# A change to a kernel

A Trainium2 kernel in raw Bass. Each change is traced through the code before it is run; then its result is given, and at the end why.

## The inputs

From the reference program:

~~~python
kernel_name = 'mk_flamingo_gated_d2_seqx_r4_0aa5ad'
~~~

The reference program's inputs, by name, type and shape:

~~~text
x: float32 [16, 128, 256]
ctx_1024: float32 [16, 128, 256]
mask_BxS2_bf0: bool [16, 128]
mask_BxSxS2_ik0: int32 [16, 128, 128]
g_xattn: float32 [2]
g_ffn: float32 [2]
L0_xattn_Wq: float32 [256, 256]
L0_xattn_bq: float32 [256]
L0_xattn_Wk: float32 [256, 256]
L0_xattn_bk: float32 [256]
L0_xattn_Wv: float32 [256, 256]
L0_xattn_bv: float32 [256]
L0_ffn_router_w1: float32 [256, 128]
L0_ffn_router_w2: float32 [128, 16]
L0_ffn_w1: float32 [16, 256, 512]
L0_ffn_w2: float32 [16, 256, 512]
L0_ffn_w3: float32 [16, 512, 256]
L1_xattn_w_q: float32 [256, 256]
L1_xattn_w_k: float32 [256, 256]
L1_xattn_w_v: float32 [256, 256]
L1_xattn_w_o: float32 [256, 256]
L1_xattn_b_o: float32 [256]
L1_ffn_router_w: float32 [256, 32]
L1_ffn_w_gate: float32 [32, 256, 192]
L1_ffn_w_up: float32 [32, 256, 192]
L1_ffn_w_down: float32 [32, 192, 256]
L1_ffn_sh_gate: float32 [256, 512]
L1_ffn_sh_up: float32 [256, 512]
L1_ffn_sh_down: float32 [512, 256]
L1_ffn_sh_gate_w: float32 [256, 1]
~~~

## The kernel

This version passes the check below. Parts that the changes do not touch are left out, as marked.

~~~python
import concourse.bass as bass
from concourse import mybir
from contextlib import ExitStack
ACT = mybir.ActivationFunctionType
ALU = mybir.AluOpType
AX_X = mybir.AxisListType.X
F32 = mybir.dt.float32
BF16 = mybir.dt.bfloat16
F32R = mybir.dt.float32r
I32 = mybir.dt.int32
U8 = mybir.dt.uint8
U32 = mybir.dt.uint32
B, S, D = 16, 128, 256
# ... lines 14 to 26 left out
class Resident:
    def __init__(self, nc, ctx):
        def sb(name, shape, dt=F32):
            return ctx.enter_context(nc.sbuf_tensor(name, shape, dt))
        self.X = sb("X", [128, B, D])
        self.ident = sb("ident", [128, 128])
# ... lines 33 to 43 left out
        self.banks = [ctx.enter_context(nc.psum_tensor(f"bank{i}", [128, 512], F32)) for i in range(8)]
# ... lines 45 to 78 left out
def attention0_phase(nc, r, a, rows, shares, w_raw, raw_in, xtok, xn_dram, x_dram):
# ... lines 80 to 86 left out
    S_BANKS, PT_BANKS, OT = r.banks[0:4], r.banks[4:6], r.banks[7]
    KV, LOW, HIGH = r.banks[6], r.banks[6][:, 0:D], r.banks[6][:, D:2 * D]
# ... lines 89 to 91 left out
    UNIT_BANKS = (r.banks[0], r.banks[1], r.banks[2], r.banks[3], r.banks[6], r.banks[5])
# ... lines 93 to 96 left out
    with ExitStack() as ctx:
        def sb(name, shape, dt=F32):
            return ctx.enter_context(nc.sbuf_tensor("b0_" + name, shape, dt))
        def sem(name):
            return ctx.enter_context(nc.semaphore("b0_" + name))
# ... lines 102 to 117 left out
        P = [sb(f"P{n}", [128, NJ, NG, S]) for n in range(2)]
# ... lines 119 to 129 left out
        hid = P[0][:, :, :, :].rearrange("p j g s -> p (j g s)")
# ... lines 131 to 143 left out
        XK, HID, LOGITS = (r.banks[0:2], r.banks[2:4]), (r.banks[6], r.banks[5]), (r.banks[7], r.banks[4])
        TURNED = r.banks[0:2]
# ... lines 146 to 225 left out
        def _(pool):
# ... lines 227 to 256 left out
            for t in (r.ident, r.ident_bf):
                nc.gpsimd.memset(t[:, :], 0.0).then_inc(zeroed, 1)
            pool.wait_ge(zeroed, 2)
            for t in (r.ident, r.ident_bf):
# ... lines 261 to 269 left out
            nc.gpsimd.tensor_copy(own_cols[:, :, :].rearrange("p o (j n) -> p o j n", j=STRIPS),
                                  r.ident[:, :].rearrange("p (j o n) -> p o j n", j=STRIPS, o=2)).then_inc(own_made, 1)
# ... lines 272 to 303 left out
        def _(pe):
            def rows_and_queries(t):
                if t >= -2:
                    pe.wait_ge(v_sb, t + 3)
                if t + 3 < B:
                    pe.wait_ge(xb_sb, t + 4)
                    for k in range(KD):
                        last = nc.tensor.transpose(LOW[:, k * S:(k + 1) * S], xb[(t + 3) % 2][:, k * 128:(k + 1) * 128],
                                                   r.ident[:, :])
# ... lines 313 to 345 left out
            def turn_p(b, j):
# ... lines 347 to 352 left out
                for g in range(NG):
                    last = nc.tensor.transpose(pt_bank(b, j + 1)[:, g * S:(g + 1) * S], P[b % 2][:, j, g, :], r.ident[:, :])
# ... lines 355 to 365 left out
            def turn_back(b):
                pe.wait_ge(osT_sb, b + 1)
                pe.wait_ge(pt_sb, NJ * b + 3)
                for j in range(NJ):
                    last = nc.tensor.transpose(pt_bank(b + 1, 0)[:, j * S:(j + 1) * S], osT[:, j, :], r.ident[:, :])
                last.then_inc(o_ps, 1)
            def turn_group(g):
# ... lines 373 to 378 left out
                for k in range(KD):
                    for n in range(NB):
                        last = nc.tensor.transpose(XK[g % 2][k][:, n * S:(n + 1) * S],
                                                   XN[:, g * NB + n, k * 128:(k + 1) * 128], r.ident[:, :])
# ... lines 383 to 394 left out
            def logits(g):
# ... lines 396 to 398 left out
                for n in range(NB):
                    b = g * NB + n
                    at_col = PAD - (b % HB) * E0
                    last = nc.tensor.matmul(LOGITS[b // HB][:, 0:S], w2[:, at_col:at_col + 128], hid[:, b * S:(b + 1) * S],
# ... lines 403 to 464 left out
            nc.tensor.transpose(TURNED[0][:, 0:128], atf[:, :, :].rearrange("p h c -> p (h c)"), r.ident[:, :]
# ... lines 466 to 469 left out
            nc.tensor.transpose(TURNED[1][:, 0:128], share[:, :, :].rearrange("p h c -> p (h c)"), r.ident[:, :]
                                ).then_inc(turned_ps, 1)
        @block.scalar
        def _(act):
# ... lines 474 to 484 left out
            def take_p(b, j):
# ... lines 486 to 488 left out
                nc.scalar.copy(pT[j % 2][:, :, :].rearrange("p g s -> p (g s)"), pt_bank(b, j + 1)[:, :]).then_inc(pt_sb, 1)
            def take_sums(b):
# ... lines 491 to 493 left out
                nc.scalar.copy(osT[:, :, :].rearrange("p j s -> p (j s)"), OT[:, :]).then_inc(osT_sb, 1)
# ... lines 495 to 500 left out
            for whole, parts in ((wkv, wkv_parts), (wq, wq_parts)):
                nc.scalar.copy(parts[0][:, :, :], whole[:, :, :]).then_inc(w_hi, 1)
# ... lines 503 to 507 left out
            def take_group(g):
                act.wait_ge(xt_ps, g + 1)
                nc.scalar.copy(rT[:, 1, g * NB * S:(g + 1) * NB * S], XK[g % 2][1][:, :]).then_inc(xt1_sb, 1)
            def silu(g):
                act.wait_ge(h_ps, g + 1)
                nc.scalar.activation(hid[:, g * NB * S:(g + 1) * NB * S], HID[g % 2][:, :], ACT.Silu).then_inc(h_sb, 1)
            def take_unit(u):
                act.wait_ge(unit_ps, u + 1)
                if u < NKEYS:
                    g, half = u // 2, u % 2
                    nc.scalar.copy(r.kT[:, half, g * CG:(g + 1) * CG, :].rearrange("p b s -> p (b s)"), unit_bank(u)[:, :]
                                   ).then_inc(unit_sb, 1)
                else:
# ... lines 521 to 523 left out
                    nc.scalar.copy(r.V[:, n:n + 2, :].rearrange("p b d -> p (b d)"), unit_bank(u)[:, :]).then_inc(unit_sb, 1)
# ... lines 525 to 768 left out
class Attention1Inputs:
# ... lines 770 to 772 left out
    def __init__(self, nc, ctx):
        def sb(name, shape, dt=F32):
            return ctx.enter_context(nc.sbuf_tensor("b1_" + name, shape, dt))
# ... lines 776 to 799 left out
def attention1_phase(nc, r, a, early, w_raw, shared_in, x_dram, wgu, wgu_in):
    NJ, NG, NC, HP = STRIPS, 4, early.NC, 32
    S_BANKS, PT_BANKS, OT = r.banks[0:4], r.banks[4:6], r.banks[7]
    LOW, HIGH = r.banks[6][:, 0:D], r.banks[6][:, D:2 * D]
# ... lines 804 to 815 left out
    with ExitStack() as ctx:
        def sb(name, shape, dt=F32):
            return ctx.enter_context(nc.sbuf_tensor("b1_" + name, shape, dt))
        def sem(name):
            return ctx.enter_context(nc.semaphore("b1_" + name))
# ... lines 821 to 829 left out
        P = [late[:, n * NJ * NG * S:(n + 1) * NJ * NG * S].rearrange("p (j g s) -> p j g s", j=NJ, g=NG) for n in range(2)]
# ... lines 831 to 901 left out
        def _(pe):
            def next_values(u):
                for n in range(2):
                    b = 2 * u + n
                    for k in range(KD):
                        first = (b % 4 * KD + k) * S
                        last = nc.tensor.matmul(r.banks[u][:, n * D:(n + 1) * D], w_raw[b // 4][:, first:first + S], wv[:, k, :],
                                                start=k == 0, stop=k == KD - 1)
                last.then_inc(unit_ps, 1)
            def turn_rows(t):
# ... lines 912 to 922 left out
                for out, x in rows:
                    for k in range(KD):
                        last = nc.tensor.transpose(out[:, k * S:(k + 1) * S], x[:, k * 128:(k + 1) * 128], r.ident[:, :])
# ... lines 926 to 956 left out
            def turn_p(b, j):
# ... lines 958 to 963 left out
                for g in range(NG):
                    last = nc.tensor.transpose(pt_bank(b, TURN_USE[j])[:, g * S:(g + 1) * S], P[b % 2][:, j, g, :], r.ident[:, :])
# ... lines 966 to 979 left out
            def turn_back(b):
                pe.wait_ge(osT_sb, b + 1)
                pe.wait_ge(pt3_sb, b + 1)
                for j in range(NJ):
                    last = nc.tensor.transpose(pt_bank(b + 1, BACK_USE)[:, j * S:(j + 1) * S], osT[:, j, :], r.ident[:, :])
# ... lines 985 to 1024 left out
        def _(act):
# ... lines 1026 to 1031 left out
            def take_p(b, j):
# ... lines 1033 to 1035 left out
                nc.scalar.copy(pT[j % 2][:, :, :].rearrange("p g s -> p (g s)"), pt_bank(b, TURN_USE[j])[:, :]).then_inc(pt_sb, 1)
# ... lines 1037 to 1039 left out
            def take_values(u):
                act.wait_ge(unit_ps, u + 1)
                n = EARLY_V + 2 * u
                nc.scalar.copy(r.V[:, n:n + 2, :].rearrange("p b d -> p (b d)"), r.banks[u][:, :]).then_inc(unit_sb, 1)
# ... lines 1044 to 1065 left out
        def _(dve):
# ... lines 1067 to 1074 left out
            def take_turned(t):
                dve.wait_ge(turned_ps, t + 4)
                part = slice(0 if t + 3 < B else 1, 2 if t >= 1 else 1)
                nc.vector.tensor_copy(turned[t % 2][:, part, :, :].rearrange("p o k s -> p (o k s)"),
                                      r.banks[6][:, part.start * D:part.stop * D]).then_inc(turned_sb, 1)
# ... lines 1080 to 1170 left out
def experts0_phase(nc, r, a, rows, shares, w_raw, raw_in, xtok, xn_dram, x_dram, early):
    NH, NQ, NF = 2, 8, 2 * KF0
    SLOTS = 4 * 128
# ... lines 1174 to 1176 left out
    with ExitStack() as ctx:
        def sb(name, shape, dt=F32):
            return ctx.enter_context(nc.sbuf_tensor("e0_" + name, shape, dt))
        def sem(name):
            return ctx.enter_context(nc.semaphore("e0_" + name))
# ... lines 1182 to 1186 left out
        hid = [sb(f"hid{n}", [128, SLOTS]) for n in range(2)]
# ... lines 1188 to 1194 left out
        XK, G_BANK, U_BANK, EO = r.banks[0:2], r.banks[2:4], r.banks[4:6], r.banks[6:8]
# ... lines 1196 to 1230 left out
        def _(pe):
            def turn_over(e, h):
                pe.wait_ge(tok_in[h], e * 64 + 64)
                pe.wait_ge(xg_sb, e * 2 * NH + 2 * h + A_XG)
                for k in range(KD):
                    for n in range(4):
                        last = nc.tensor.transpose(XK[k][:, n * 128:(n + 1) * 128], xtok[h * 4 + n][:, k * 128:(k + 1) * 128],
                                                   r.ident[:, :])
# ... lines 1239 to 1283 left out
        def _(act):
            for s, ahead in ((sg_sb, A_SG), (hid_sb, A_HID), (y_sb, A_Y), (xg_sb, A_XG), (eo_ps, A_EO)):
                act.sem_inc(s, ahead)
            def split_weights(e, v, n, more=True):
# ... lines 1288 to 1290 left out
                nc.scalar.copy(w_parts[v][n][0][:, :], w_raw[n][:, :]).then_inc(w_hi, 1)
            def split_tokens(e, v, h):
                act.wait_ge(xt_ps, e * NH + h + 1)
                for k in range(KD):
                    nc.scalar.copy(xg[v][0][:, k, h * SLOTS:(h + 1) * SLOTS], XK[k][:, :]).then_inc(xg_hi, 1)
            def turn(i, first_turn, last_turn):
                for v in range(2):
                    e = i * 2 + v
                    more = not (last_turn and v == 1)
                    for f in range(NF):
# ... lines 1301 to 1304 left out
                        nc.scalar.copy(hidden[0][:, f, :], hid[f % 2][:, :]).then_inc(hi_sb, 1)
# ... lines 1306 to 1327 left out
        def _(dve):
# ... lines 1329 to 1338 left out
            def turn(i, first_turn, last_turn):
                for v in range(2):
                    e = i * 2 + v
                    more = not (last_turn and v == 1)
                    for f in range(NF):
# ... lines 1344 to 1348 left out
                        nc.vector.tensor_tensor(hid[f % 2][:, :], sg[f % 2][:, :], U_BANK[f % 2][:, :], ALU.mult
                                                ).then_inc(hid_sb, 1)
                        dve.wait_ge(hi_sb, n + 1)
                        nc.vector.tensor_tensor(hidden[1][:, f, :], hid[f % 2][:, :], hidden[0][:, f, :].bitcast(F32),
# ... lines 1353 to 1366 left out
FT = F1 // 3
KFS = FS // 128
TT, PT = 64, 128
PAIRS = -(-(B * S * TOPK + E1 * (TT - 1)) // PT)
def routing1_phase(nc, r, a, pair, w_raw, spare, shared_in, wgu, wgu_in, w4, tile_expert, tile_rows, tile_dest, xn_dram, xt, x_in):
# ... lines 1372 to 1374 left out
    with ExitStack() as ctx:
        def sb(name, shape, dt=F32):
            return ctx.enter_context(nc.sbuf_tensor("d1_" + name, shape, dt))
        def sem(name):
            return ctx.enter_context(nc.semaphore("d1_" + name))
# ... lines 1380 to 1393 left out
        ex, expert, member, totals, mine, before = (
            table_bf[:, 2 * n * B * E1:2 * (n + 1) * B * E1].bitcast(F32).rearrange("p (b e) -> p b e", b=B) for n in range(6))
# ... lines 1396 to 1407 left out
        earlier = sb("earlier", [128, 128], BF16)
# ... lines 1409 to 1422 left out
        places = sb("places", [128, PT])
# ... lines 1424 to 1441 left out
        XK, LOG = (r.banks[0:2], r.banks[2:4]), r.banks[4:8]
        G_BANK, U_BANK, Y = r.banks[0:2], r.banks[2:4], r.banks[6:8]
        BEFORE, TOTALS = r.banks[4], r.banks[5]
        MAP, TE = r.banks[4], r.banks[5]
# ... lines 1446 to 1458 left out
        def _(pool):
# ... lines 1460 to 1464 left out
            iota(places[:, :], [[1, PT]])
# ... lines 1466 to 1504 left out
        def _(pe):
            def turn_over(t):
# ... lines 1507 to 1510 left out
                for k in range(KD):
                    for n in range(NB):
                        last = nc.tensor.transpose(XK[t % 2][k][:, n * S:(n + 1) * S], xn[t][:, n, k * 128:(k + 1) * 128],
                                                   r.ident[:, :])
# ... lines 1515 to 1532 left out
            def down(i, between=None):
                pe.wait_ge(hid_sb, (i + 1) * KFS)
                for n in range(NB):
                    if i > 0 and n % 2 == 0:
                        pe.wait_ge(y_sb, (i - 1) * NB + n + 2)
                    for f in range(KFS):
                        last = nc.tensor.matmul(Y[n // 2][:, n % 2 * D:(n % 2 + 1) * D], hidden[i % 2][:, f, n * S:(n + 1) * S], wd[:, f, :],
# ... lines 1540 to 1575 left out
            def name_experts(f):
                if f == 0:
                    pe.wait_ge(te_sb, 1)
                    for u in range(2):
                        last = nc.tensor.matmul(TE[0:1, u * 128:(u + 1) * 128], te[:, u:u + 1], r.ident[:, :], start=True, stop=True)
# ... lines 1581 to 1591 left out
        def _(act):
            for t in range(NT):
                act.wait_ge(xt_ps, t + 1)
                nc.scalar.copy(xT[:, 1, t * NB * S:(t + 1) * NB * S], XK[t % 2][1][:, :]).then_inc(xt1_sb, 1)
# ... lines 1596 to 1598 left out
            for m in range(NT * KFS):
# ... lines 1600 to 1604 left out
                nc.scalar.copy(us[m % 2][:, :], U_BANK[m % 2][:, :]).then_inc(us_sb, 1)
        @block.vector
        def _(dve):
# ... lines 1608 to 1611 left out
            def added(i):
                for n in range(NB):
# ... lines 1614 to 1616 left out
                    nc.vector.scalar_tensor_tensor(out=r.X[:, b, :], in0=Y[n // 2][:, n % 2 * D:(n % 2 + 1) * D],
# ... lines 1618 to 1628 left out
            def mark_tile(n):
# ... lines 1630 to 1641 left out
                if n % 2 == 0:
                    nc.vector.tensor_tensor(
                        at_place[n % NMAP], places[:, :].rearrange("p (o n) -> p o n", o=1).broadcast_to((128, UNITS, PT)),
                        place_of[:, :, :].rearrange("p b (k o) -> p (b k) o", o=1)[:, part, :].broadcast_to((128, UNITS, PT)), ALU.is_equal
# ... lines 1646 to 1694 left out
            ch.link(nc.vector.tensor_copy(totals[:, :, :].rearrange("p b e -> p (b e)"), TOTALS[:, :]))
            for b in range(B):
                ch.link(nc.vector.tensor_tensor(upto[:, b + 1, :], upto[:, b, :], totals[:, b, :], ALU.add))
            ch.link(nc.vector.tensor_scalar(whole[:, :], upto[:, B, :], float(TT - 1), None, ALU.add))
            ch.link(nc.vector.tensor_scalar(tiled[:, :], whole[:, :], TT.bit_length() - 1, None, ALU.logical_shift_right))
            ch.link(nc.vector.tensor_copy(ntiles[:, :], tiled[:, :]))
            ch.link(nc.vector.tensor_tensor_scan(ends[:, :], ntiles[:, :], zeros[:, :], 0.0, ALU.add, ALU.add))
            for u in range(2):
                last = nc.vector.tensor_scalar(done[:, u, :], ends[:, :], tile_at[:, u:u + 1], None, ALU.is_le)
            ch.link(last)
            ch.link(nc.vector.tensor_reduce(te[:, :], done[:, :, :], AX_X, ALU.add))
            nc.vector.tensor_scalar(te[:, :], te[:, :], float(E1 - 1), None, ALU.min).then_inc(te_sb, 1)
            ch.link(nc.vector.tensor_tensor(first[:, :], ends[:, :], ntiles[:, :], ALU.subtract))
            ch.link(nc.vector.tensor_scalar(first[:, :], first[:, :], float(TT), None, ALU.mult))
            ch.link(nc.vector.tensor_tensor(before[:, :, :], before[:, :, :], upto[:, 0:B, :], ALU.add))
            ch.link(nc.vector.tensor_tensor(before[:, :, :], before[:, :, :],
                                            first[:, :].rearrange("p (o e) -> p o e", o=1).broadcast_to((128, B, E1)), ALU.add))
            for k in range(TOPK):
                ch.link(nc.vector.tensor_tensor(mine[:, :, :], choice[k][:, :, :], before[:, :, :], ALU.mult))
                ch.link(nc.vector.tensor_reduce(slotf[:, :, k], mine[:, :, :], AX_X, ALU.add))
            ch.link(nc.vector.tensor_copy(slot[:, :, :], slotf[:, :, :]))
            nc.vector.tensor_scalar(parts[0][:, :, :], slot[:, :, :], PT.bit_length() - 1, None, ALU.logical_shift_right)
            ch.link(nc.vector.tensor_scalar(parts[1][:, :, :], slot[:, :, :], PT - 1, None, ALU.bitwise_and))
            nc.vector.tensor_copy(tile_of[:, :, :], parts[0][:, :, :])
            nc.vector.tensor_copy(place_of[:, :, :], parts[1][:, :, :]).then_inc(parts_sb, 1)
            added(0)
            dve.wait_ge(parts_sb, 1)
            for n in range(2):
                mark_tile(n)
            dve.wait_ge(te_ps, 1)
            nc.vector.tensor_copy(tile_expert[:, :, :], TE[0:1, 0:256].rearrange("p (u n) -> p u n", u=2)[:, :, 0:PAIRS])
            mark_tile(2)
            gated(2, 0, 2)
            mark_tile(3)
            mark_tile(4)
            gated(2, 2, KFS)
            mark_tile(5)
            mark_tile(6)
            added(1)
            mark_tile(7)
            gated(3, 0, 3)
            dve.wait_ge(map_ps, ROUNDS)
            nc.vector.tensor_scalar(empty, MAP[:, PAIRS:2 * PAIRS], 0.0, 2.0 ** 20, ALU.is_equal, ALU.mult)
            ch.link(nc.vector.tensor_scalar(found, MAP[:, 0:PAIRS], float(TOPK * B), -1.0, ALU.mult, ALU.add))
            ch.link(nc.vector.tensor_tensor(found, found, MAP[:, PAIRS:2 * PAIRS], ALU.add))
            ch.link(nc.vector.tensor_tensor(tile_dest[:, :], found, empty, ALU.add))
            ch.link(nc.vector.tensor_scalar(clipped[:, :], tile_dest[:, :], TOPK.bit_length() - 1, B * S - 1,
                                            ALU.logical_shift_right, ALU.bitwise_and))
            nc.vector.tensor_copy(tile_rows[:, :], clipped[:, :]).then_inc(rows_sb, 1)
            gated(3, 3, KFS)
            added(2)
            added(3)
def experts1_phase(nc, r, a, pair, w_raw, spare, w4, tile_expert, tile_rows, tile_dest, xn_dram, ys_dram, wgu, wgu_in, xt, x_in, out):
    NBUF, NDOWN = 3, 6
    NXT = len(x_in)
    HALVES = (slice(0, FT), slice(FT, 2 * FT))
    with ExitStack() as ctx:
        def sb(name, shape, dt=F32):
            return ctx.enter_context(nc.sbuf_tensor("e1_" + name, shape, dt))
        def sem(name):
            return ctx.enter_context(nc.semaphore("e1_" + name))
        wt = [[w_raw[v][:, 0:KD * 2 * F1], sb(f"wt{v}_1", [128, KD * 2 * F1])] for v in range(NBUF)]
        NY = 4
        picked = [spare[:, :, :].rearrange("p (u k) d -> p u k d", u=2)]
        idle = [r.kT[:, :, :, :].rearrange("p o b s -> p (o b s)"), r.V[:, :, :].rearrange("p b d -> p (b d)")]
        whole = 2 * TOPK * D
        picked += [t[:, n * whole:(n + 1) * whole].rearrange("p (u k d) -> p u k d", u=2, k=TOPK)
                   for t, n in ((idle[0], 0), (idle[0], 1), (idle[1], 0))]
        rest = idle[1][:, whole:2 * whole]
        wd = [[[p[rows, u, 0:3, :] for u in range(2)] for rows in HALVES] for p in picked[1:NDOWN // 2 + 1]]
        xT = [sb(f"xT{v}", [128, KD, PT]) for v in range(2)]
        sg = [sb(f"sg{v}", [PT, F1]) for v in range(2)]
        hid = [sb(f"hid{v}", [PT, 3, 2, FT]) for v in range(2)]
        hidT = sb("hidT", [2 * FT, 3, PT])
        yt = [t[:, KD * 2 * F1:] for t in w_raw] + [rest[:, v * D:(v + 1) * D] for v in range(4, 8)] + [sb("yt", [128, D])]
        y_out = [sem(f"y_out{v}") for v in range(NXT)]
        wd_in = [sem(f"wd_in{v}") for v in range(NDOWN)]
        xt_ps, xt_sb, wt0_sb, wt1_sb, gu_ps, sg_sb, hid_sb, ht_ps, ht_sb, y_ps, y_sb = (sem(n) for n in (
            "xt_ps", "xt_sb", "wt0_sb", "wt1_sb", "gu_ps", "sg_sb", "hid_sb", "ht_ps", "ht_sb", "y_ps", "y_sb"))
        diag = [sb(f"diag{n}", [128, TOPK, 128]) for n in range(2)]
        p_in = [sem(f"p_in{n}") for n in range(NY)]
        even_sb, diag_sb, odd_ps, odd_sb, chain = (sem(n) for n in ("even_sb", "diag_sb", "odd_ps", "odd_sb", "dve_chain"))
        even_out, odd_out = sem("even_out"), sem("odd_out")
        XT, GU, HT, Y = r.banks[0:2], r.banks[2:4], r.banks[4], r.banks[6:8]
        def half(u):
            return slice(u * TT, (u + 1) * TT)
        block = ctx.enter_context(nc.Block(no_gpsimd_drain=True))
        @block.sync
        def _(sp):
            def load_down(t):
                for u in range(2):
                    e = sp.value_load(tile_expert[0:1, u, t:t + 1], min_val=0, max_val=E1 - 1)
                    sp.dma_start(wd[t % NDOWN // 2][t % 2][u].rearrange("p c n -> p (c n)"),
                                 a["L1_down"][bass.ds(e, 1), :, :].rearrange("o p n -> p (o n)")).then_inc(wd_in[t % NDOWN], 16)
            for t in range(NDOWN):
                load_down(t)
            for t in range(PAIRS - NDOWN):
                sp.wait_ge(y_ps, t + 1)
                load_down(t + NDOWN)
            for v in range(NXT):
                sp.wait_ge(y_out[v], 16 * len(range(v, PAIRS, NXT)))
            rows = ys_dram.rearrange("(s n u k) d -> s n (u k d)", n=B // 2, u=2, k=TOPK)
            def load_pair(n):
                sp.dma_start(picked[n % NY][:, :, :, :].rearrange("p u k d -> p (u k d)"), rows[:, n, :]).then_inc(p_in[n % NY], 16)
            for n in range(NY):
                load_pair(n)
            for n in range(B // 2):
                sp.wait_ge(even_sb, n + 1)
                if n + NY < B // 2:
                    sp.wait_ge(odd_ps, n + 1)
                    load_pair(n + NY)
                sp.dma_start(out[2 * n, :, :], r.X[:, 2 * n, :]).then_inc(even_out, 16)
            sp.wait_ge(even_out, 16 * B // 2)
        @block.gpsimd
        def _(pool):
            def gather(t):
                pool.wait_ge(xt_ps, t - NXT + 1)
                nc.gpsimd.indirect_dma_start(
                    out=xt[t % NXT][:, :], out_offset=None, in_=xn_dram[:, :],
                    in_offset=bass.IndirectOffsetOnAxis(ap=tile_rows[:, t:t + 1], axis=0)).then_inc(x_in[t % NXT], 16)
            def scatter(t):
                pool.wait_ge(y_sb, t + 1)
                nc.gpsimd.indirect_dma_start(
                    out=ys_dram[:, :], out_offset=bass.IndirectOffsetOnAxis(ap=tile_dest[:, t:t + 1], axis=0),
                    in_=yt[t % NXT][:, :], in_offset=None, bounds_check=TOPK * B * S - 1, oob_is_err=False
                    ).then_inc(y_out[t % NXT], 16)
            for t in range(0, PAIRS, 2):
                for u in (t, t + 1):
                    if u + NXT < PAIRS:
                        gather(u + NXT)
                for u in (t, t + 1):
                    scatter(u)
        @block.tensor
        def _(pe):
            def turn_over(t):
                pe.wait_ge(x_in[t % NXT], (t // NXT + 1) * 16)
                for k in range(KD):
                    last = nc.tensor.transpose(XT[t % 2][:, k * PT:(k + 1) * PT], xt[t % NXT][:, k * 128:(k + 1) * 128],
                                               r.ident[:, :])
                last.then_inc(xt_ps, 1)
            def up(t):
                pe.wait_ge(wt0_sb, t + 1)
                pe.wait_ge(wt1_sb, t + 1)
                pe.wait_ge(xt_sb, t + 1)
                if t >= 2:
                    pe.wait_ge(hid_sb, t - 1)
                for k in range(KD):
                    for u in range(2):
                        last = nc.tensor.matmul(GU[t % 2][half(u), 0:2 * F1], xT[t % 2][:, k, half(u)],
                                                wt[t % NBUF][u][:, k * 2 * F1:(k + 1) * 2 * F1], start=k == 0, stop=k == KD - 1)
                last.then_inc(gu_ps, 1)
# ... lines 1846 to 1861 stand in the diff
                                                    wd[t % NDOWN // 2][s][u][:, c, :], start=c == 0, stop=c == 2)
                        if c == 2:
                            last.then_inc(y_ps, 1)
            for t in (0, 1):
                turn_over(t)
            for t in (0, 1):
                up(t)
            for t in (2, 3):
                turn_over(t)
            for t in range(0, PAIRS, 2):
                if t + 2 < PAIRS:
                    up(t + 2)
                    up(t + 3)
                turn_hidden(t)
                if t + 4 < PAIRS:
                    turn_over(t + 4)
                    turn_over(t + 5)
                down(t)
            pe.wait_ge(xt_sb, PAIRS)
            for n in range(B // 2):
                pe.wait_ge(p_in[n % NY], (n // NY + 1) * 16)
                pe.wait_ge(diag_sb, n + 1)
                if n >= 2:
                    pe.wait_ge(odd_sb, n - 1)
                nc.tensor.matmul(XT[n % 2][:, 0:D], r.ident[:, :], r.X[:, 2 * n + 1, :], start=True, stop=False)
                for k in range(TOPK):
                    last = nc.tensor.matmul(XT[n % 2][:, 0:D], diag[n % 2][:, k, :], picked[n % NY][:, 1, k, :],
                                            start=False, stop=k == TOPK - 1)
                last.then_inc(odd_ps, 1)
        @block.scalar
        def _(act):
            def take_weights(t):
                e = act.value_load(tile_expert[0:1, 0, t:t + 1], min_val=0, max_val=E1 - 1)
                nc.scalar.copy(wt[t % NBUF][0][:, :], wgu[:, bass.ds(e, 1), :].rearrange("p o n -> p (o n)")
                               ).then_inc(wt0_sb, 1)
            def gate(t):
# ... lines 1898 to 1905 stand in the diff
            gate(0)
            take_weights(NBUF)
            gate(1)
            for t in range(0, PAIRS, 2):
                if t + 2 < PAIRS:
                    gate(t + 2)
                    gate(t + 3)
                take_hidden(t)
                if t + 4 < PAIRS:
                    take_weights(t + 4)
                    take_weights(t + 5)
            def spread(n):
                if n >= 2:
                    act.wait_ge(odd_ps, n - 1)
                for k in range(TOPK):
                    last = nc.scalar.activation(diag[n % 2][:, k, :], r.ident[:, :], ACT.Copy, scale=w4[:, 2 * n + 1, k:k + 1])
                last.then_inc(diag_sb, 1)
            spread(0)
            spread(1)
            for n in range(B // 2):
                act.wait_ge(odd_ps, n + 1)
                nc.scalar.copy(r.X[:, 2 * n + 1, :], XT[n % 2][:, 0:D]).then_inc(odd_sb, 1)
                if n + 2 < B // 2:
                    spread(n + 2)
                act.wait_ge(odd_sb, n + 1)
                act.dma_start(out[2 * n + 1, :, :], r.X[:, 2 * n + 1, :]).then_inc(odd_out, 16)
            act.wait_ge(odd_out, 16 * B // 2)
        @block.vector
        def _(dve):
            def take_weights(t):
                e = dve.value_load(tile_expert[0:1, 1, t:t + 1], min_val=0, max_val=E1 - 1)
                nc.vector.tensor_copy(wt[t % NBUF][1][:, :], wgu[:, bass.ds(e, 1), :].rearrange("p o n -> p (o n)")
                                      ).then_inc(wt1_sb, 1)
            def take_tokens(t):
                dve.wait_ge(xt_ps, t + 1)
                nc.vector.tensor_copy(xT[t % 2][:, :, :].rearrange("p k t -> p (k t)"), XT[t % 2][:, 0:D]).then_inc(xt_sb, 1)
            def gated(t):
                dve.wait_ge(sg_sb, t + 1)
                nc.vector.tensor_tensor(hid[t // 2 % 2][:, :, t % 2, :], sg[t % 2][:, :].rearrange("p (c n) -> p c n", c=3),
                                        GU[t % 2][:, F1:2 * F1].rearrange("p (c n) -> p c n", c=3), ALU.mult).then_inc(hid_sb, 1)
            def take_result(t):
                dve.wait_ge(y_ps, t + 1)
                if t >= NXT:
                    dve.wait_ge(y_out[t % NXT], (t // NXT) * 16)
                nc.vector.tensor_copy(yt[t % NXT][:, :], Y[t % 2][:, 0:D]).then_inc(y_sb, 1)
            dve.wait_ge(wgu_in, 16 * E1 // WGU_STEP)
            take_tokens(0)
            take_tokens(1)
            for t in range(NBUF):
                take_weights(t)
            gated(0)
            take_tokens(2)
            take_weights(NBUF)
            gated(1)
            take_tokens(3)
            for t in range(0, PAIRS, 2):
                if t + 2 < PAIRS:
                    gated(t + 2)
                    gated(t + 3)
                if t + 4 < PAIRS:
                    take_tokens(t + 4)
                    take_tokens(t + 5)
                    take_weights(t + 4)
                    take_weights(t + 5)
                take_result(t)
                take_result(t + 1)
            ch = Chain(dve, chain)
            for n in range(B // 2):
                dve.wait_ge(p_in[n % NY], (n // NY + 1) * 16)
                for k in range(TOPK):
                    last = nc.vector.scalar_tensor_tensor(
                        out=r.X[:, 2 * n, :], in0=picked[n % NY][:, 0, k, :], scalar=w4[:, 2 * n, k:k + 1],
                        in1=r.X[:, 2 * n, :], op0=ALU.mult, op1=ALU.add)
                    if k < TOPK - 1:
                        ch.link(last)
                last.then_inc(even_sb, 1)
def build(nc, a, out):
    with ExitStack() as ctx:
        r = Resident(nc, ctx)
        xn_dram, x_dram = (nc.dram_tensor(n, (B * S, D), F32, kind="Internal").ap() for n in ("xn_dram", "x_dram"))
# ... lines 1986 to 2049 left out
~~~

## The check

Each version is built for the chip and then run in the instruction-level simulator with its race detector on. The run must end, and the outputs must be finite and agree with the reference within bounds. A version can fail by a data race, a semaphore race, a deadlock, NaN or inf, wrong values, a read of memory that it has not written, or a refusal by the build. The simulator fills memory that was never written with NaN and refuses most reads of bytes that still belong to an earlier tile. The race detector takes semaphore waits and drains, with what follows from them, as order. Queue order serves between TensorE's matmuls and transposes, except in the row-tile case below; on another engine it does not order a compute instruction's write after an earlier compute instruction's read, whatever the distance. It also counts as data races, when nothing orders them, two engines on one PSUM bank and 32-partition quadrant, reads included; two matmuls from different row tiles of one tiling mode into one bank and quadrant; and two Pool instructions in which different Q7 cores both read or both write the same 16 partitions, the cores being counted from each operand's start partition. A wait on an engine's compute instruction covers its earlier compute instructions. Most reads of SBUF or PSUM bytes last written under another tensor's name are refused, padding included.

## Change 1, to the kernel above

~~~diff
--- before.py
+++ after.py
@@ -1846,16 +1846,16 @@
             def turn_hidden(t):
                 pe.wait_ge(hid_sb, t + 2)
                 for c in range(3):
-                    last = nc.tensor.transpose(HT[:, c * PT:(c + 1) * PT], hid[t // 2 % 2][:, c, :, :].rearrange("p s n -> p (s n)"),
-                                               r.ident[:, :])
-                last.then_inc(ht_ps, 1)
+                    nc.tensor.transpose(HT[:, c * PT:(c + 1) * PT], hid[t // 2 % 2][:, c, :, :].rearrange("p s n -> p (s n)"),
+                                        r.ident[:, :]).then_inc(ht_ps, 1)
             def down(t):
                 for s in range(2):
                     pe.wait_ge(wd_in[(t + s) % NDOWN], ((t + s) // NDOWN + 1) * 32)
-                pe.wait_ge(ht_sb, t // 2 + 1)
                 if t >= 2:
                     pe.wait_ge(y_sb, t)
                 for c in range(3):
+                    if c < 2:
+                        pe.wait_ge(ht_sb, t + c + 1)
                     for s in range(2):
                         for u in range(2):
                             last = nc.tensor.matmul(Y[s][half(u), 0:D], hidT[HALVES[s], c, half(u)],
@@ -1898,8 +1898,10 @@
                 act.wait_ge(gu_ps, t + 1)
                 nc.scalar.activation(sg[t % 2][:, :], GU[t % 2][:, 0:F1], ACT.Silu).then_inc(sg_sb, 1)
             def take_hidden(t):
-                act.wait_ge(ht_ps, t // 2 + 1)
-                nc.scalar.copy(hidT[:, :, :].rearrange("p c t -> p (c t)"), HT[:, 0:3 * PT]).then_inc(ht_sb, 1)
+                act.wait_ge(ht_ps, t // 2 * 3 + 1)
+                nc.scalar.copy(hidT[:, 0, :], HT[:, 0:PT]).then_inc(ht_sb, 1)
+                act.wait_ge(ht_ps, t // 2 * 3 + 3)
+                nc.scalar.copy(hidT[:, 1:3, :].rearrange("p c t -> p (c t)"), HT[:, PT:3 * PT]).then_inc(ht_sb, 1)
             act.wait_ge(wgu_in, 16 * E1 // WGU_STEP)
             for t in range(NBUF):
                 take_weights(t)
~~~

### Trace

1. The hunks in order.
 - PE `turn_hidden`: the three transposes into HT (`r.banks[4]`, columns 0:128, 128:256, 256:384) each increment `ht_ps`, so it rises by 3 per pair of tiles instead of 1.
 - PE `down`: the single wait `ht_sb >= t // 2 + 1` is removed. Inside the c loop, c=0 waits `ht_sb >= t + 1` and c=1 waits `ht_sb >= t + 2`.
 - ACT `take_hidden`: one copy of `HT[:, 0:3 * PT]` becomes two. The first is `HT[:, 0:PT]` into `hidT[:, 0, :]` after `ht_ps >= t // 2 * 3 + 1`. The second is `HT[:, PT:3 * PT]` into `hidT[:, 1:3, :]` after `ht_ps >= t // 2 * 3 + 3`. Each increments `ht_sb`.

2. Counts of `ht_ps`. The loop takes t = 0, 2, 4 and so on. At t=0 PE makes 1, 2, 3 and ACT waits for 1 and 3. At t=2 PE makes 4, 5, 6 and ACT waits for 4 and 6. At t=10, t // 2 is 5, so PE makes 16, 17, 18 and ACT waits for 16 and 18. At the last pair, t = PAIRS - 2, the same formula gives the first and third increments of that pair, since PAIRS - 2 = t and t // 2 pairs came before. No wait exceeds what PE supplies.

3. Counts of `ht_sb`. ACT adds 2 per pair. At t=0 `down` waits for 1 and then 2. At t=2 it waits for 3 and 4. At t=10 ten increments came before, and the waits are 11 and 12. At c=2 there is no wait, and its data `hidT[:, 2, :]` comes from the second copy, which the wait at c=1 already covers. Values match.

4. Could the order of instructions now form a cycle? PE at t=0 issues up(2), up(3), turn_hidden(0), turn_over(4), turn_over(5), down(0). The three transposes wait only on `hid_sb >= 2`, as before. ACT at t=0 issues gate(2), gate(3), take_hidden(0). gate(2) needs `gu_ps >= 3`, made by up(2), which PE issues before turn_hidden(0). The first copy needs the first transpose and the second needs the third, and neither transpose waits for ACT's copies. Then down(0) waits for both. No cycle is visible.

5. Is any semaphore raised by two sources? The printed code raises `ht_ps` only from PE in `turn_hidden` and `ht_sb` only from ACT in `take_hidden`. Each is one engine's increments in program order, so a given value names one instruction. That closes the semaphore race.

6. Reuse of `hidT` by the next pair. ACT's first copy at t=2 writes `hidT[:, 0, :]`, which down(0) read on PE. ACT waits `ht_ps >= 4`, set by the first transpose of turn_hidden(2). In PE's order that follows down(0), and a wait on an engine's compute instruction covers its earlier compute instructions. The read is ordered ahead of the write.

7. Reuse of HT by the next pair. The transposes of turn_hidden(2) overwrite bank 4 after ACT's copies of pair 0. PE passed `ht_sb >= 2` in down(0) at c=1, so both copies are complete before turn_hidden(2) is issued. That direction across pairs is closed.

8. What about HT within one pair? The facts at t=0:
 - PE: `nc.tensor.transpose(HT[:, c * PT:(c + 1) * PT], ...)` for c = 0, 1, 2, back to back, each with `.then_inc(ht_ps, 1)`. No wait stands between them.
 - ACT: `act.wait_ge(ht_ps, t // 2 * 3 + 1)`, which is 1, then `nc.scalar.copy(hidT[:, 0, :], HT[:, 0:PT])`.
 The value 1 says that the c=0 transpose has finished. It says nothing of c=1 and c=2. Those write columns 128:256 and 256:384, while ACT reads 0:128. The bytes are disjoint.

9. Do disjoint columns suffice? HT is `r.banks[4]`, created as `[128, 512]` F32, which is 2048 bytes per partition and thus exactly one bank. All three column ranges lie in it: bytes 0:512, 512:1024 and 1024:1536. Both sides name all partitions through `HT[:, ...]`, so all four quadrants are shared. The Trainium skill's PSUM page says that a PE write and a ScalarE read of one bank and quadrant collide whatever columns they touch, and that the guard must be by bank and quadrant, not by address. The check counts this as a data race.

10. Is there another order between ACT's first copy and the transposes c=1, c=2? In one direction, ACT would need `ht_ps >= 3` before the first copy; it waits for it only afterwards, in `act.wait_ge(ht_ps, t // 2 * 3 + 3)`. In the other, PE would need `ht_sb >= 1` between c=0 and c=1 of `turn_hidden`; the first such wait is in `down`, after all three transposes. ACT's preceding waits, `gu_ps` in gate(2) and gate(3), name up(2) and up(3), which come before turn_hidden(0). So nothing orders the copy with c=1 or c=2, and the same holds at t=2 with the values 4 and 6, and in every later pair. The removed form waited on an increment carried by the last transpose, which covered all three.

11. The second copy waits for 3 and so has all transposes behind it. Its only other neighbour in bank 4 is the next pair's turn_hidden, closed in step 7.

12. Remaining places. Operands: ScalarE reads PSUM in fp32 and writes SBUF, which is legal; `hidT[:, 0, :]` and `HT[:, 0:PT]` are both 128 columns, and `hidT[:, 1:3, :]` against `HT[:, PT:3 * PT]` are both 256. In `down`, Y's accumulation runs over c with start at c=0 and stop at c=2; a wait between c=0 and c=1 lets no other PE instruction in, so the groups keep their order. All `hidT` data is written before its read. Values would be right on an ordered schedule.

13. Weighing. Counts, cycles, shapes and buffer reuse all close. One fault stands: ACT's read of `HT[:, 0:PT]` shares bank 4 and all quadrants with PE's unfinished transposes c=1 and c=2, unordered from the first pair on. It does not depend on unseen lines. The forecast is a data race in the form of a PSUM bank conflict, met at t=0.

Verdict before the run: it fails with a data race (chance of passing: 3 in 100).

### Result

The version failed with a data race.

~~~text
PsumBankConflict: PSUM bank conflict (core 0): Activation READ(bank4) and the earlier PE WRITE(bank4) both use PSUM bank 4, partitions 0-31, and nothing orders them: the earlier instruction is PE instruction #5897 and engine Activation is only synchronized with PE instructions through #5895.
Prior Instruction I-13716 :  PE Matmult out=[dt.float32@bank4_set+256:[[512, 128], [1, 128]]] in=[dt.float32@ident_set:[[128, 128], [1, 128]], dt.float32@e1_hid0_set+256:[[384, 128], [1, 128]]] start_tensor_calc=True stop_tensor_calc=True is_transpose=True tile_size=(128, 128) tile_position=(0, 0)  update:S[e1_ht_ps]++1
Current Instruction I-15527 : ACT TensorCopy wait:S[e1_ht_ps]>=1 out=[dt.float32@e1_hidT_set:[[384, 128], [1, 128]]] in=[dt.float32@bank4_set:[[512, 128], [1, 128]]]  update:S[e1_ht_sb]++1
~~~

## Trying a fix

Steps 8 to 10 found this: ACT I-15527 waits `e1_ht_ps` >= 1, which covers PE #5895; #5897 (I-13716, c=2, +256) still writes bank 4. Moving c=1 and c=2 to bank 5, unnamed in this phase, separates them and keeps the early copy.

~~~diff
--- before.py
+++ after.py
@@ -1776,5 +1776,5 @@
         even_sb, diag_sb, odd_ps, odd_sb, chain = (sem(n) for n in ("even_sb", "diag_sb", "odd_ps", "odd_sb", "dve_chain"))
         even_out, odd_out = sem("even_out"), sem("odd_out")
-        XT, GU, HT, Y = r.banks[0:2], r.banks[2:4], r.banks[4], r.banks[6:8]
+        XT, GU, HT, Y = r.banks[0:2], r.banks[2:4], r.banks[4:6], r.banks[6:8]
         def half(u):
             return slice(u * TT, (u + 1) * TT)
@@ -1847,5 +1847,5 @@
                 pe.wait_ge(hid_sb, t + 2)
                 for c in range(3):
-                    nc.tensor.transpose(HT[:, c * PT:(c + 1) * PT], hid[t // 2 % 2][:, c, :, :].rearrange("p s n -> p (s n)"),
+                    nc.tensor.transpose(HT[(c + 1) // 2][:, c // 2 * PT:(c // 2 + 1) * PT], hid[t // 2 % 2][:, c, :, :].rearrange("p s n -> p (s n)"),
                                         r.ident[:, :]).then_inc(ht_ps, 1)
             def down(t):
@@ -1900,7 +1900,7 @@
             def take_hidden(t):
                 act.wait_ge(ht_ps, t // 2 * 3 + 1)
-                nc.scalar.copy(hidT[:, 0, :], HT[:, 0:PT]).then_inc(ht_sb, 1)
+                nc.scalar.copy(hidT[:, 0, :], HT[0][:, 0:PT]).then_inc(ht_sb, 1)
                 act.wait_ge(ht_ps, t // 2 * 3 + 3)
-                nc.scalar.copy(hidT[:, 1:3, :].rearrange("p c t -> p (c t)"), HT[:, PT:3 * PT]).then_inc(ht_sb, 1)
+                nc.scalar.copy(hidT[:, 1:3, :].rearrange("p c t -> p (c t)"), HT[1][:, 0:2 * PT]).then_inc(ht_sb, 1)
             act.wait_ge(wgu_in, 16 * E1 // WGU_STEP)
             for t in range(NBUF):
~~~

The first copy reads bank 4, written only by c=0; the second reads bank 5 after all three transposes. `down` waits for both copies before the next pair reuses either bank. No count changes. The new risk is bank 5's earlier use in `routing1_phase`, as `TE` and `TOTALS`: DVE reads them before its `gated` calls raise `hid_sb`, which the transposes await. An unseen user of bank 5 is the small remaining doubt. Chance of passing: 92 in 100.

The patched version passed the check.

The run confirms that the patch closes the reported conflict with no new one; it was not run on a chip. It cures the fault: the waits and the early copy stay, and the phase's unused bank 5 is given up. The forecast names bank 5's earlier use as `TE` and `TOTALS`; `LOG`, which is `r.banks[4:8]`, takes it in too, and the lines that read `LOG` are left out. The forecast's doubt about an unseen user rested on left-out lines.

## Why change 1 failed

The rule, in the check's text and on the Trainium skill's PSUM page, is that two engines must be ordered per bank and quadrant, disjoint columns included. Before the change, one increment on the last transpose covered all three writes before ACT read. A chip would be harmed if the accesses overlap: the PSUM page reports a collision error and mostly wrong data for the reader. Change 1 was not run on a chip.

The trace in hindsight. The forecast was right, and by the real cause; steps 8 to 10 decided it. The message names c=2 of the two transposes that step 10 finds unordered with the first copy. The patched version keeps every count and wait of the change, so its pass supports the counts in steps 2 and 3 and the reuse across pairs in steps 6 and 7. Step 7's argument then serves both banks, since `down` waits for both copies.

To carry over. When one completion signal over several TensorE writes is split so that another engine can start early, check whether the writes still pending share a PSUM bank and quadrant with that engine's early access, be it a read or a write. Disjoint columns of one bank do not separate them.
